# A change to a kernel

A Trainium2 kernel in Tile for eight cores. Each change is traced through the code before it is run; then its result is given, and at the end why.

## The inputs

From the reference program:

~~~python
kernel_name = 'mk_flamingo_gated_d1_seqx_r8_ebb956'
~~~

The reference program's inputs, by name, type and shape, before any split over the cores:

~~~text
x: bfloat16 [32, 100, 128]
ctx_1024: bfloat16 [32, 1444, 128]
g_xattn: bfloat16 [1]
g_ffn: bfloat16 [1]
L0_xattn_Wq: bfloat16 [128, 128]
L0_xattn_Wk: bfloat16 [128, 128]
L0_xattn_Wv: bfloat16 [128, 128]
L0_xattn_Wo: bfloat16 [128, 128]
L0_xattn_bo: bfloat16 [128]
L0_ffn_router_w: bfloat16 [8, 128]
L0_ffn_w1: bfloat16 [8, 128, 256]
L0_ffn_w2: bfloat16 [8, 256, 128]
~~~

## The kernel

This version passes the check below.

~~~python
import numpy as np
from concourse import bass, mybir
F32 = mybir.dt.float32
BF = mybir.dt.bfloat16
ALU = mybir.AluOpType
ACT = mybir.ActivationFunctionType
ENG = mybir.EngineType
CORES = ("core_a", "core_b", "hbm")
NB, T, D, E = 4, 100, 128, 8
NK = 448
def input_shard_spec():
    return {"x": (CORES, None, None), "ctx_1024": (CORES, None, None)}
def kernel(tc, ins, outs):
    nc = tc.nc
    x, ctx, out = ins["x"], ins["ctx_1024"], outs[0]
    SCALE = float(1.0 / np.sqrt(np.float32(8)))
    uid = [0]
    with (
        tc.sbuf_pool(name="sb", bufs=1) as sb,
        tc.psum_pool(name="ps", bufs=1) as ps,
        tc.manual_schedule(engines={ENG.PE, ENG.Activation, ENG.DVE, ENG.Pool, ENG.SP}),
    ):
        def bank(k, shape, dt=F32, nb=1):
            uid[0] += 1
            n = int(np.prod(shape[1:]))
            t = ps.tile(
                [128, nb * (512 if dt == F32 else 1024)], dt, offset=2048 * k, name=f"b{k}_{uid[0]}"
            )
            v = t[0 : shape[0], 0:n]
            if len(shape) == 3:
                v = v.rearrange("p (a b) -> p a b", a=shape[1])
            elif len(shape) == 4:
                v = v.rearrange("p (a b c) -> p a b c", a=shape[1], b=shape[2])
            return v
        def S(shape, dt, nm):
            return sb.tile(shape, dt, name=nm)
        xt = S([T, 2, 2, D], BF, "xt")
        nc.sync.dma_start(
            out=xt[:].rearrange("p h j d -> p h (j d)"),
            in_=x.rearrange("b t d -> (b t d)").rearrange("(h p f) -> p h f", h=2, p=T),
        )
        ct = S([T, NB, D], BF, "ct")
        nc.scalar.dma_start(out=ct[:], in_=ctx[:, 0:T, :].rearrange("b t d -> t b d"))
        wa = {n: S([D, D], BF, "wa" + n) for n in ["Wk", "Wq", "Wv", "Wo"]}
        nc.sync.dma_start(out=wa["Wk"][:], in_=ins["L0_xattn_Wk"][:, :])
        nc.sync.dma_start(out=wa["Wq"][:], in_=ins["L0_xattn_Wq"][:, :])
        nc.scalar.dma_start(out=wa["Wv"][:], in_=ins["L0_xattn_Wv"][:, :])
        nc.sync.dma_start(out=wa["Wo"][:], in_=ins["L0_xattn_Wo"][:, :])
        gs = S([T, 2], BF, "gs")
        nc.sync.dma_start(out=gs[:, 0:1], in_=ins["g_xattn"][:].partition_broadcast(T))
        nc.sync.dma_start(out=gs[:, 1:2], in_=ins["g_ffn"][:].partition_broadcast(T))
        bo = S([T, D], BF, "bo")
        nc.sync.dma_start(out=bo[:], in_=ins["L0_xattn_bo"][:].partition_broadcast(T))
        rw = S([E, D], BF, "rw")
        nc.sync.dma_start(out=rw[:], in_=ins["L0_ffn_router_w"][:, :])
        w1s = S([D, E, 256], BF, "w1s")
        nc.sync.dma_start(out=w1s[:], in_=ins["L0_ffn_w1"].rearrange("e d f -> d e f"))
        w2s = S([128, E, 2, D], BF, "w2s")
        nc.sync.dma_start(
            out=w2s[:].rearrange("p e c d -> p e (c d)"),
            in_=ins["L0_ffn_w2"].rearrange("e (p c) d -> p e (c d)", c=2),
        )
        scr = S([1, 2], F32, "scr")
        nc.vector.memset(scr[:], 0.0)
        nc.scalar.activation(scr[:, 1:2], scr[:, 0:1], ACT.Exp)
        identb = S([128, 128], BF, "identb")
        nc.gpsimd.memset(identb[:], 1.0)
        nc.gpsimd.affine_select(
            identb[:], identb[:], pattern=[[-1, 128]], compare_op=ALU.is_equal, fill=0.0, base=0, channel_multiplier=1
        )
        tri = S([128, 64], BF, "tri")
        nc.vector.memset(tri[:], 1.0)
        for hh in range(2):
            tv = tri[64 * hh : 64 * hh + 64, :]
            nc.gpsimd.affine_select(
                tv, tv, pattern=[[1, 64]], compare_op=ALU.is_ge, fill=0.0, base=0, channel_multiplier=-1
            )
        hm3 = S([128, 4, 4], F32, "hm3")
        nc.vector.memset(hm3[:], 1.0)
        nc.gpsimd.affine_select(
            hm3[:], hm3[:], pattern=[[-32, 4], [-8, 4]], compare_op=ALU.is_ge, fill=0.0, base=0, channel_multiplier=1
        )
        nc.gpsimd.affine_select(
            hm3[:], hm3[:], pattern=[[32, 4], [8, 4]], compare_op=ALU.is_ge, fill=0.0, base=7, channel_multiplier=-1
        )
        mhalf = S([T, 1], F32, "mhalf")
        nc.vector.memset(mhalf[:], -0.5)
        identf = S([128, 128], F32, "identf")
        nc.vector.tensor_copy(identf[:], identb[:])
        hm = S([128, 4], F32, "hm")
        nc.vector.tensor_reduce(
            hm[:], hm3[:].rearrange("p g j -> p j g"), axis=mybir.AxisListType.X, op=ALU.max
        )
        ctT = S([D, NK], BF, "ctT")
        nc.vector.memset(ctT[:, 400:NK], 0.0)
        vx = S([128, 4, 16, 9], BF, "vx")
        nc.vector.memset(vx[:, :, :, 8:9], 1.0)
        pA = [[S([128, 828], BF, f"pA{h}{g}") for g in range(2)] for h in range(2)]
        pB = [[S([128, 288], BF, f"pB{h}{g}") for g in range(2)] for h in range(2)]
        for h in range(2):
            for g in range(2):
                nc.vector.memset(pA[h][g][:, 800:828], 0.0)
        hTs = [S([128, 2, 428], BF, f"hT{i}") for i in range(3)]
        for i in range(3):
            nc.vector.memset(hTs[i][:, :, 400:428], 0.0)
        def ln_stats(src, nm):
            st = S([T, 2, 6], F32, nm + "st")
            mv = S([T, 2, 2], F32, nm + "mv")
            ve = S([T, 2], F32, nm + "ve")
            rs = S([T, 2], F32, nm + "rs")
            for j in range(2):
                nc.vector.bn_stats(st[:, j, :], src[:, j, :])
            for j in range(2):
                nc.vector.bn_aggr(mv[:, j, :], st[:, j, :])
            nc.vector.tensor_scalar(ve[:], mv[:, :, 1], 1e-5, None, ALU.add)
            nc.gpsimd.tensor_tensor(rs[:], ve[:], mhalf[:].to_broadcast([T, 2]), ALU.pow)
            return mv, rs
        def ln_apply(dst, src, mv, rs):
            for j in range(2):
                nc.vector.tensor_scalar(
                    dst[:, j, :], src[:, j, :], mv[:, j, 0:1], rs[:, j : j + 1], ALU.subtract, ALU.mult
                )
        ln1 = [ln_stats(xt[:, h, :, :], f"l1{h}") for h in range(2)]
        pst = bank(0, [128, 4, T], BF)
        for b in range(NB):
            nc.tensor.transpose(pst[:, b, :], ct[:, b, :], identb[0:T, 0:T])
        nc.scalar.copy(ctT[:, 0:400].rearrange("p (b t) -> p b t", b=4), pst)
        pswk = bank(1, [128, D], BF)
        nc.tensor.transpose(pswk, wa["Wk"][:], identb[:])
        WkT = S([128, D], BF, "WkT")
        nc.scalar.copy(WkT[:], pswk)
        psw = bank(2, [128, 3, D], BF)
        for i, n in enumerate(["Wq", "Wv", "Wo"]):
            nc.tensor.transpose(psw[:, i, :], wa[n][:], identb[:])
        wT = S([128, 3, D], BF, "wT")
        nc.scalar.copy(wT[:], psw)
        WqT, WvT, WoT = (wT[:, i, :] for i in range(3))
        psk = bank(3, [128, NK])
        nc.tensor.matmul(psk, WkT[:], ctT[:], start=True, stop=True)
        kT = S([128, NK], BF, "kT")
        nc.scalar.copy(kT[:], psk)
        psv = bank(0, [128, 2, 2, D])
        for hf in range(2):
            for ab in range(2):
                for bi in range(2):
                    k0 = (2 * hf + bi) * T + 64 * ab
                    nc.tensor.matmul(
                        psv[64 * bi : 64 * bi + 64, hf, ab, :], ctT[:, k0 : k0 + 64], WvT, start=True, stop=True
                    )
        qx = S([128, NB, 4, T], BF, "qx")
        xn = [S([T, 2, D], BF, f"xn{h}") for h in range(2)]
        def query(h):
            ln_apply(xn[h], xt[:, h, :, :], *ln1[h])
            px = bank(6, [128, 2, T], BF)
            for j in range(2):
                nc.tensor.transpose(px[:, j, :], xn[h][:, j, :], identb[0:T, 0:T])
            xnT = S([128, 2 * T], BF, f"xnT{h}")
            nc.vector.tensor_copy(xnT[:].rearrange("p (t j) -> p j t", j=2), px)
            psq = bank(7, [128, 2, T])
            nc.tensor.matmul(psq.rearrange("p b t -> p (b t)"), WqT, xnT[:], start=True, stop=True)
            for j in range(4):
                o = qx[:, 2 * h : 2 * h + 2, j, :]
                if j % 2 == 0:
                    nc.vector.tensor_scalar(o, psq, hm[:, j : j + 1], None, ALU.mult)
                else:
                    nc.scalar.mul(o, psq, hm[:, j : j + 1])
        def scores(h, gp, which):
            k = 2 * gp if which == 0 else 4
            uid[0] += 1
            s = ps.tile([128, 2, 512], F32, offset=2048 * k, name=f"s{uid[0]}")
            for gi in range(2):
                g = 2 * gp + gi
                r = slice(32 * g, 32 * g + 32)
                for bi in range(2):
                    b = 2 * h + bi
                    o = slice(64 * bi, 64 * bi + 64)
                    if which == 0:
                        nc.tensor.matmul(
                            s[o, gi, 0:400], kT[r, b * T : b * T + 64],
                            qx[r, b, :, :].rearrange("p j t -> p (j t)"), start=True, stop=True,
                        )
                    else:
                        nc.tensor.matmul(
                            s[o, gi, 0:144], kT[r, b * T + 64 : b * T + 128], qx[r, b, :, 64:T],
                            start=True, stop=True,
                        )
            return s
        def expo(h, gp, which, s):
            n = 400 if which == 0 else 144
            p = (pA if which == 0 else pB)[h][gp]
            nc.scalar.activation(
                p[:, 0 : 2 * n].rearrange("p (g f) -> p g f", g=2), s[:, :, 0:n], ACT.Exp, scale=SCALE
            )
        def mask(h, gp, which):
            m = 64 if which == 0 else 36
            p = (pA if which == 0 else pB)[h][gp]
            n = 800 if which == 0 else 288
            v = p[:, 0:n].rearrange("p (g t) -> p g t", g=8)[:, :, 0:m]
            nc.vector.tensor_tensor(v, v, tri[:, 0:m].unsqueeze(1).to_broadcast([128, 8, m]), ALU.mult)
        def pv(h, gp, y):
            pyf = y
            for ab in range(2):
                for hh in range(8):
                    hd = gp * 8 + hh
                    for bi in range(2):
                        if ab == 0:
                            rr = slice(64 * bi, 64 * bi + 64)
                            nc.tensor.matmul(
                                pyf[:, bi, 9 * hd : 9 * hd + 9],
                                pA[h][gp][rr, hh * T : hh * T + 128],
                                vx[rr, 2 * h, hd, :],
                                start=(hd == 0), stop=False,
                            )
                        else:
                            rr = slice(64 * bi, 64 * bi + 36)
                            nc.tensor.matmul(
                                pyf[64:T, bi, 9 * hd : 9 * hd + 9],
                                pB[h][gp][rr, hh * 36 : hh * 36 + 36],
                                vx[rr, 2 * h + 1, hd, :],
                                start=False, stop=False,
                            )
            if gp == 1:
                for bi in range(2):
                    rr = slice(64 * bi, 64 * bi + 64)
                    nc.tensor.matmul(
                        pyf[:, bi, 144:153], pA[h][0][rr, 0:128], vx[rr, 2 * h, 0, :], start=False, stop=True
                    )
        rD = [S([T, 2, 16], F32, f"rD{h}") for h in range(2)]
        yn = [S([T, 2, D], BF, f"yn{h}") for h in range(2)]
        yT = [S([128, T, 2], BF, f"yT{h}") for h in range(2)]
        x1 = [S([T, 2, D], F32, f"x1{h}") for h in range(2)]
        x2 = [S([T, 2, D], F32, f"x2{h}") for h in range(2)]
        x2T = [S([128, 2, T], BF, f"x2T{h}") for h in range(2)]
        x2F = [S([128, 2, T], F32, f"x2F{h}") for h in range(2)]
        def norm_y(h, pyf):
            v = pyf[0:T, :, 0:144].rearrange("p b (h n) -> p b h n", n=9)
            nc.vector.reciprocal(rD[h][:], v[:, :, :, 8])
            nc.vector.tensor_tensor(
                yn[h][:].rearrange("p b (n d) -> p b n d", d=8), v[:, :, :, 0:8],
                rD[h][:].unsqueeze(3).to_broadcast([T, 2, 16, 8]), ALU.mult,
            )
        def y_T(h, copy):
            p = bank(6, [128, 2, T], BF)
            for bi in range(2):
                nc.tensor.transpose(p[:, bi, :], yn[h][:, bi, :], identb[0:T, 0:T])
            copy(yT[h][:].rearrange("p t j -> p (t j)"), p.rearrange("p b t -> p (b t)"))
        def wo(h):
            p = bank(7, [T, 2, D])
            for j in range(2):
                nc.tensor.matmul(p[:, j, :], yT[h][:, :, j], WoT, start=True, stop=True)
            return p
        def resid(h, p):
            nc.vector.scalar_tensor_tensor(x1[h][:], p, tg[:, 0:1], xb[:, h, :, :], ALU.mult, ALU.add)
        def x2_T(h):
            p = bank(6, [128, 2, T])
            for j in range(2):
                nc.tensor.transpose(p[:, j, :], x2[h][:, j, :], identf[0:T, 0:T])
            nc.scalar.copy(x2T[h][:], p)
            nc.scalar.copy(x2F[h][:], p)
        wg = [S([T, 2, E], F32, f"wg{h}") for h in range(2)]
        def logits(h):
            lg = bank(7, [T, 2, E])
            for j in range(2):
                nc.tensor.matmul(lg[:, j, :], x2F[h][:, j, :], rwT[:], start=True, stop=True)
            return lg
        def router(h, lg):
            ls = S([T, 2, E], F32, f"ls{h}")
            nc.vector.tensor_copy(ls[:], lg)
            m8 = S([T, 2, 8], F32, f"m8{h}")
            for j in range(2):
                nc.vector.max(m8[:, j, :], ls[:, j, :])
            dl = S([T, 2], F32, f"dl{h}")
            nc.vector.tensor_tensor(dl[:], m8[:, :, 0], m8[:, :, 1], ALU.subtract)
            th = S([T, 2], F32, f"th{h}")
            nc.scalar.activation(th[:], dl[:], ACT.Tanh, scale=0.5)
            w = wg[h]
            s = S([T, 2, E], F32, f"s{h}")
            bc = lambda ap: ap.to_broadcast([T, 2, E])
            nc.vector.tensor_tensor(w[:], ls[:], bc(m8[:, :, 0:1]), ALU.is_equal)
            nc.vector.tensor_tensor(s[:], ls[:], bc(m8[:, :, 1:2]), ALU.is_ge)
            tw = S([T, 2], F32, f"tw{h}")
            t2 = S([T, 2], F32, f"t2{h}")
            nc.vector.tensor_scalar(tw[:], th[:], tg[:, 1:2], None, ALU.mult)
            nc.vector.tensor_scalar(t2[:], th[:], nhg[:], phg[:], ALU.mult, ALU.add)
            nc.vector.tensor_tensor(w[:], w[:], bc(tw[:].unsqueeze(2)), ALU.mult)
            nc.vector.tensor_tensor(w[:], w[:], bc(t2[:].unsqueeze(2)), ALU.add)
            nc.vector.tensor_tensor(w[:], w[:], s[:], ALU.mult)
        def mm1(h, ep):
            uid[0] += 1
            p = ps.tile([128, 2, 512], F32, offset=2048 * 2 * (ep % 2), name=f"pH{uid[0]}")
            for ei in range(2):
                for c in range(2):
                    nc.tensor.matmul(
                        p[:, ei, c * 200 : c * 200 + 200],
                        w1s[:, 2 * ep + ei, :].rearrange("p (f c) -> p c f", c=2)[:, c, :],
                        x2T[h][:].rearrange("p j t -> p (j t)"),
                        start=True, stop=True,
                    )
            return p
        def gelu(u, p):
            nc.scalar.activation(hTs[u % 3][:, :, 0:400], p[:, :, 0:400], ACT.Gelu)
        def mm2(u, ep):
            p = bank(4 + u % 2, [128, 2, 2, D])
            for ei in range(2):
                for j in range(2):
                    for c in range(2):
                        o = c * 200 + j * T
                        nc.tensor.matmul(
                            p[:, ei, j, :], hTs[u % 3][:, ei, o : o + 128], w2s[:, 2 * ep + ei, c, :],
                            start=(c == 0), stop=(c == 1),
                        )
            return p
        acc = [S([T, 2, D], F32, f"acc{h}") for h in range(2)]
        ob = [S([T, 256], BF, f"ob{h}") for h in range(2)]
        def comb(h, ep, p):
            for ei in range(2):
                e = 2 * ep + ei
                for j in range(2):
                    src = x1[h] if e == 0 else acc[h]
                    dst = ob[h][:, j * D : j * D + D] if e == E - 1 else acc[h][:, j, :]
                    nc.vector.scalar_tensor_tensor(
                        dst, p[0:T, ei, j, :], wg[h][:, j, e : e + 1], src[:, j, :], ALU.mult, ALU.add
                    )
        every = S([T, 2, 8, 256], BF, "every")
        def send(h):
            ev = every[:, h, :, :]
            with tc.collective(replica_groups=[list(range(8))], shared_outs=[ev], sems=1) as cc:
                (recv,) = cc.sems
                inc = cc.remote_dma_broadcast_einops(ev, ob[h][:], remote_sem=recv, repeat="R p f -> S p R f")
                cc.wait_inc(recv, inc, acquire=[ev])
            dst = out.rearrange("b t d -> (b t d)").rearrange("(r h p f) -> h p r f", r=8, h=2, p=T)
            nc.sync.dma_start(out=dst[h], in_=ev)
        query(0)
        nc.scalar.copy(vx[:, :, :, 0:8], psv.rearrange("p h a (n d) -> p (h a) n d", d=8))
        a00 = scores(0, 0, 0)
        b00 = scores(0, 0, 1)
        expo(0, 0, 0, a00)
        query(1)
        a01 = scores(0, 1, 0)
        expo(0, 0, 1, b00)
        b01 = scores(0, 1, 1)
        mask(0, 0, 0)
        mask(0, 0, 1)
        expo(0, 1, 0, a01)
        expo(0, 1, 1, b01)
        a10 = scores(1, 0, 0)
        b10 = scores(1, 0, 1)
        y0 = ps.tile([128, 2, 512], F32, offset=2048 * 6, name="y0")
        pv(0, 0, y0)
        a11 = scores(1, 1, 0)
        expo(1, 0, 0, a10)
        mask(0, 1, 0)
        mask(0, 1, 1)
        pv(0, 1, y0)
        expo(1, 0, 1, b10)
        b11 = scores(1, 1, 1)
        norm_y(0, y0)
        mask(1, 0, 0)
        mask(1, 0, 1)
        expo(1, 1, 0, a11)
        y_T(0, nc.vector.tensor_copy)
        expo(1, 1, 1, b11)
        tg = S([T, 2], F32, "tg")
        nc.scalar.activation(tg[:], gs[:], ACT.Tanh)
        nc.scalar.activation(scr[:, 1:2], scr[:, 0:1], ACT.Gelu)
        xb = S([T, 2, 2, D], F32, "xb")
        nc.vector.scalar_tensor_tensor(
            xb[:].rearrange("p h j d -> p (h j) d"),
            bo[:].unsqueeze(1).to_broadcast([T, 4, D]), tg[:, 0:1],
            xt[:].rearrange("p h j d -> p (h j) d"), ALU.mult, ALU.add,
        )
        nhg = S([T, 1], F32, "nhg")
        phg = S([T, 1], F32, "phg")
        nc.vector.tensor_scalar(nhg[:], tg[:, 1:2], -0.5, None, ALU.mult)
        nc.vector.tensor_scalar(phg[:], tg[:, 1:2], 0.5, None, ALU.mult)
        o0 = wo(0)
        resid(0, o0)
        y1 = ps.tile([128, 2, 512], F32, offset=2048 * 4, name="y1")
        mask(1, 1, 0)
        mask(1, 1, 1)
        l20 = ln_stats(x1[0], "l20")
        pv(1, 0, y1)
        pv(1, 1, y1)
        norm_y(1, y1)
        psr = bank(7, [128, E], BF)
        nc.tensor.transpose(psr, rw[:], identb[0:E, 0:E])
        rwT = S([D, E], F32, "rwT")
        nc.scalar.copy(rwT[:], psr)
        y_T(1, nc.scalar.copy)
        ln_apply(x2[0], x1[0], *l20)
        o1 = wo(1)
        resid(1, o1)
        x2_T(0)
        l21 = ln_stats(x1[1], "l21")
        units = [(h, ep) for h in range(2) for ep in range(4)]
        pH = {0: mm1(*units[0])}
        lg0 = logits(0)
        pH[1] = mm1(*units[1])
        router(0, lg0)
        ln_apply(x2[1], x1[1], *l21)
        gelu(0, pH[0])
        x2_T(1)
        pW = {}
        for u in range(8):
            if u + 1 < 8:
                gelu(u + 1, pH[u + 1])
            pW[u] = mm2(u, units[u][1])
            if u + 2 < 8:
                pH[u + 2] = mm1(*units[u + 2])
            comb(*units[u], pW[u])
            if u == 0:
                lg1 = logits(1)
                router(1, lg1)
            if u == 3:
                send(0)
        send(1)
~~~

## The check

Each version is built for the chip and then run in the instruction-level simulator with its race detector on. The run must end, and the outputs must be finite and agree with the reference within bounds. A version can fail by a data race, a semaphore race, a deadlock, NaN or inf, wrong values, a read of memory that it has not written, or a refusal by the build. The simulator fills memory that was never written with NaN and refuses most reads of bytes that still belong to an earlier tile. Tile gives a tile its slot at its first write; tiles of one tag take their slots in the order in which the code first writes them, while other ready work may be reordered; a deadlock over slots is found when the kernel is built.

## Change 1, to the kernel above

~~~diff
--- before.py
+++ after.py
@@ -39,13 +39,15 @@
             out=xt[:].rearrange("p h j d -> p h (j d)"),
             in_=x.rearrange("b t d -> (b t d)").rearrange("(h p f) -> p h f", h=2, p=T),
         )
-        ct = S([T, NB, D], BF, "ct")
-        nc.scalar.dma_start(out=ct[:], in_=ctx[:, 0:T, :].rearrange("b t d -> t b d"))
+        ct = S([T, 4, D], BF, "ct")
+        nc.scalar.dma_start(
+            out=ct[:].rearrange("q r d -> q (r d)"),
+            in_=ctx[:, 0:T, :].rearrange("b (p r) d -> b p (r d)", r=4),
+        )
         wa = {n: S([D, D], BF, "wa" + n) for n in ["Wk", "Wq", "Wv", "Wo"]}
         nc.sync.dma_start(out=wa["Wk"][:], in_=ins["L0_xattn_Wk"][:, :])
         nc.sync.dma_start(out=wa["Wq"][:], in_=ins["L0_xattn_Wq"][:, :])
         nc.scalar.dma_start(out=wa["Wv"][:], in_=ins["L0_xattn_Wv"][:, :])
-        nc.sync.dma_start(out=wa["Wo"][:], in_=ins["L0_xattn_Wo"][:, :])
         gs = S([T, 2], BF, "gs")
         nc.sync.dma_start(out=gs[:, 0:1], in_=ins["g_xattn"][:].partition_broadcast(T))
         nc.sync.dma_start(out=gs[:, 1:2], in_=ins["g_ffn"][:].partition_broadcast(T))
@@ -53,6 +55,7 @@
         nc.sync.dma_start(out=bo[:], in_=ins["L0_xattn_bo"][:].partition_broadcast(T))
         rw = S([E, D], BF, "rw")
         nc.sync.dma_start(out=rw[:], in_=ins["L0_ffn_router_w"][:, :])
+        nc.sync.dma_start(out=wa["Wo"][:], in_=ins["L0_xattn_Wo"][:, :])
         w1s = S([D, E, 256], BF, "w1s")
         nc.sync.dma_start(out=w1s[:], in_=ins["L0_ffn_w1"].rearrange("e d f -> d e f"))
         w2s = S([128, E, 2, D], BF, "w2s")
@@ -74,6 +77,13 @@
             tv = tri[64 * hh : 64 * hh + 64, :]
             nc.gpsimd.affine_select(
                 tv, tv, pattern=[[1, 64]], compare_op=ALU.is_ge, fill=0.0, base=0, channel_multiplier=-1
+            )
+        ntri = S([128, 36], BF, "ntri")
+        nc.vector.memset(ntri[:], 0.0)
+        for hh in range(2):
+            tv = ntri[64 * hh : 64 * hh + 64, :]
+            nc.gpsimd.affine_select(
+                tv, tv, pattern=[[1, 36]], compare_op=ALU.is_ge, fill=-1e30, base=0, channel_multiplier=-1
             )
         hm3 = S([128, 4, 4], F32, "hm3")
         nc.vector.memset(hm3[:], 1.0)
@@ -122,24 +132,42 @@
                 )
         ln1 = [ln_stats(xt[:, h, :, :], f"l1{h}") for h in range(2)]
         pst = bank(0, [128, 4, T], BF)
-        for b in range(NB):
-            nc.tensor.transpose(pst[:, b, :], ct[:, b, :], identb[0:T, 0:T])
-        nc.scalar.copy(ctT[:, 0:400].rearrange("p (b t) -> p b t", b=4), pst)
-        pswk = bank(1, [128, D], BF)
-        nc.tensor.transpose(pswk, wa["Wk"][:], identb[:])
-        WkT = S([128, D], BF, "WkT")
-        nc.scalar.copy(WkT[:], pswk)
-        psw = bank(2, [128, 3, D], BF)
-        for i, n in enumerate(["Wq", "Wv", "Wo"]):
-            nc.tensor.transpose(psw[:, i, :], wa[n][:], identb[:])
-        wT = S([128, 3, D], BF, "wT")
-        nc.scalar.copy(wT[:], psw)
-        WqT, WvT, WoT = (wT[:, i, :] for i in range(3))
-        psk = bank(3, [128, NK])
-        nc.tensor.matmul(psk, WkT[:], ctT[:], start=True, stop=True)
+        for r in range(4):
+            nc.tensor.transpose(pst[:, r, :], ct[:, r, :], identb[0:T, 0:T])
+        nc.scalar.copy(
+            ctT[:, 0:400].rearrange("p (b q r) -> p r b q", b=4, r=4), pst.rearrange("p r (b q) -> p r b q", b=4)
+        )
+        def wtrans(n, k, eng):
+            p = bank(k, [128, D], BF)
+            nc.tensor.transpose(p, wa[n][:], identb[:])
+            w = S([128, D], BF, n + "T")
+            eng(w[:], p)
+            return w[:]
+        WkT = wtrans("Wk", 1, nc.scalar.copy)
+        WqT = wtrans("Wq", 2, nc.scalar.copy)
+        psk = bank(4, [128, NK])
+        nc.tensor.matmul(psk, WkT, ctT[:], start=True, stop=True)
         kT = S([128, NK], BF, "kT")
         nc.scalar.copy(kT[:], psk)
-        psv = bank(0, [128, 2, 2, D])
+        WvT = wtrans("Wv", 3, nc.scalar.copy)
+        qx = [S([128, 2, 4, T], BF, f"qx{h}") for h in range(2)]
+        xn = [S([T, 2, D], BF, f"xn{h}") for h in range(2)]
+        def query_T(h, copy):
+            px = bank(6, [128, 2, T], BF)
+            for j in range(2):
+                nc.tensor.transpose(px[:, j, :], xn[h][:, j, :], identb[0:T, 0:T])
+            xnT = S([128, 2 * T], BF, f"xnT{h}")
+            copy(xnT[:].rearrange("p (t j) -> p j t", j=2), px)
+            return xnT
+        def q_mm(xnT, k):
+            psq = bank(k, [128, 2, T])
+            nc.tensor.matmul(psq.rearrange("p b t -> p (b t)"), WqT, xnT[:], start=True, stop=True)
+            return psq
+        ln_apply(xn[0], xt[:, 0, :, :], *ln1[0])
+        xnT0 = query_T(0, nc.vector.tensor_copy)
+        q0a = q_mm(xnT0, 7)
+        q0b = q_mm(xnT0, 2)
+        psv = bank(5, [128, 2, 2, D])
         for hf in range(2):
             for ab in range(2):
                 for bi in range(2):
@@ -147,42 +175,41 @@
                     nc.tensor.matmul(
                         psv[64 * bi : 64 * bi + 64, hf, ab, :], ctT[:, k0 : k0 + 64], WvT, start=True, stop=True
                     )
-        qx = S([128, NB, 4, T], BF, "qx")
-        xn = [S([T, 2, D], BF, f"xn{h}") for h in range(2)]
-        def query(h):
-            ln_apply(xn[h], xt[:, h, :, :], *ln1[h])
-            px = bank(6, [128, 2, T], BF)
-            for j in range(2):
-                nc.tensor.transpose(px[:, j, :], xn[h][:, j, :], identb[0:T, 0:T])
-            xnT = S([128, 2 * T], BF, f"xnT{h}")
-            nc.vector.tensor_copy(xnT[:].rearrange("p (t j) -> p j t", j=2), px)
-            psq = bank(7, [128, 2, T])
-            nc.tensor.matmul(psq.rearrange("p b t -> p (b t)"), WqT, xnT[:], start=True, stop=True)
-            for j in range(4):
-                o = qx[:, 2 * h : 2 * h + 2, j, :]
-                if j % 2 == 0:
-                    nc.vector.tensor_scalar(o, psq, hm[:, j : j + 1], None, ALU.mult)
-                else:
-                    nc.scalar.mul(o, psq, hm[:, j : j + 1])
-        def scores(h, gp, which):
-            k = 2 * gp if which == 0 else 4
+        for i in range(2):
+            nc.vector.tensor_scalar(qx[0][:, :, i, :], q0a, hm[:, i : i + 1], None, ALU.mult)
+        for i in range(2, 4):
+            nc.scalar.mul(qx[0][:, :, i, :], q0b, hm[:, i : i + 1])
+        tg = S([T, 2], F32, "tg")
+        nc.scalar.activation(tg[:], gs[:], ACT.Tanh)
+        nc.scalar.copy(vx[:, :, :, 0:8], psv.rearrange("p h a (n d) -> p (h a) n d", d=8))
+        def stile(k):
             uid[0] += 1
-            s = ps.tile([128, 2, 512], F32, offset=2048 * k, name=f"s{uid[0]}")
+            return ps.tile([128, 2, 512], F32, offset=2048 * k, name=f"s{uid[0]}")
+        def scores(h, gp, which, k):
+            s = stile(k)
+            for gi in range(2):
+                g = 2 * gp + gi
+                r = slice(32 * g, 32 * g + 32)
+                if which == 1:
+                    nc.tensor.matmul(
+                        s[:, gi, 0:144].rearrange("p (j t) -> p j t", j=4), identb[:],
+                        ntri[:].unsqueeze(1).to_broadcast([128, 4, 36]), start=True, stop=False,
+                    )
             for gi in range(2):
                 g = 2 * gp + gi
                 r = slice(32 * g, 32 * g + 32)
                 for bi in range(2):
-                    b = 2 * h + bi
+                    k0 = (2 * h + bi) * T
                     o = slice(64 * bi, 64 * bi + 64)
                     if which == 0:
                         nc.tensor.matmul(
-                            s[o, gi, 0:400], kT[r, b * T : b * T + 64],
-                            qx[r, b, :, :].rearrange("p j t -> p (j t)"), start=True, stop=True,
+                            s[o, gi, 0:400], kT[r, k0 : k0 + 64],
+                            qx[h][r, bi, :, :].rearrange("p j t -> p (j t)"), start=True, stop=True,
                         )
                     else:
                         nc.tensor.matmul(
-                            s[o, gi, 0:144], kT[r, b * T + 64 : b * T + 128], qx[r, b, :, 64:T],
-                            start=True, stop=True,
+                            s[o, gi, 0:144], kT[r, k0 + 64 : k0 + 128], qx[h][r, bi, :, 64:T],
+                            start=False, stop=True,
                         )
             return s
         def expo(h, gp, which, s):
@@ -191,103 +218,99 @@
             nc.scalar.activation(
                 p[:, 0 : 2 * n].rearrange("p (g f) -> p g f", g=2), s[:, :, 0:n], ACT.Exp, scale=SCALE
             )
-        def mask(h, gp, which):
-            m = 64 if which == 0 else 36
-            p = (pA if which == 0 else pB)[h][gp]
-            n = 800 if which == 0 else 288
-            v = p[:, 0:n].rearrange("p (g t) -> p g t", g=8)[:, :, 0:m]
-            nc.vector.tensor_tensor(v, v, tri[:, 0:m].unsqueeze(1).to_broadcast([128, 8, m]), ALU.mult)
-        def pv(h, gp, y):
-            pyf = y
-            for ab in range(2):
-                for hh in range(8):
-                    hd = gp * 8 + hh
-                    for bi in range(2):
-                        if ab == 0:
-                            rr = slice(64 * bi, 64 * bi + 64)
-                            nc.tensor.matmul(
-                                pyf[:, bi, 9 * hd : 9 * hd + 9],
-                                pA[h][gp][rr, hh * T : hh * T + 128],
-                                vx[rr, 2 * h, hd, :],
-                                start=(hd == 0), stop=False,
-                            )
-                        else:
-                            rr = slice(64 * bi, 64 * bi + 36)
-                            nc.tensor.matmul(
-                                pyf[64:T, bi, 9 * hd : 9 * hd + 9],
-                                pB[h][gp][rr, hh * 36 : hh * 36 + 36],
-                                vx[rr, 2 * h + 1, hd, :],
-                                start=False, stop=False,
-                            )
-            if gp == 1:
+        def mask(h, gp):
+            v = pA[h][gp][:, 0:800].rearrange("p (g t) -> p g t", g=8)[:, :, 0:64]
+            nc.vector.tensor_tensor(v, v, tri[:].unsqueeze(1).to_broadcast([128, 8, 64]), ALU.mult)
+        def pv(h, gp, ab, y):
+            for hh in range(8):
+                hd = gp * 8 + hh
                 for bi in range(2):
-                    rr = slice(64 * bi, 64 * bi + 64)
-                    nc.tensor.matmul(
-                        pyf[:, bi, 144:153], pA[h][0][rr, 0:128], vx[rr, 2 * h, 0, :], start=False, stop=True
-                    )
-        rD = [S([T, 2, 16], F32, f"rD{h}") for h in range(2)]
+                    if ab == 0:
+                        rr = slice(64 * bi, 64 * bi + 64)
+                        nc.tensor.matmul(
+                            y[:, bi, 9 * hd : 9 * hd + 9], pA[h][gp][rr, hh * T : hh * T + 128],
+                            vx[rr, 2 * h, hd, :], start=(hd == 0), stop=False,
+                        )
+                    else:
+                        rr = slice(64 * bi, 64 * bi + 36)
+                        nc.tensor.matmul(
+                            y[64:T, bi, 9 * hd : 9 * hd + 9], pB[h][gp][rr, hh * 36 : hh * 36 + 36],
+                            vx[rr, 2 * h + 1, hd, :], start=False, stop=False,
+                        )
+        def pv_close(h, y):
+            for bi in range(2):
+                rr = slice(64 * bi, 64 * bi + 64)
+                nc.tensor.matmul(
+                    y[:, bi, 144:153], pA[h][0][rr, 0:128], vx[rr, 2 * h, 0, :], start=False, stop=True
+                )
+        rD = S([T, 2, 2, 16], F32, "rD")
         yn = [S([T, 2, D], BF, f"yn{h}") for h in range(2)]
         yT = [S([128, T, 2], BF, f"yT{h}") for h in range(2)]
         x1 = [S([T, 2, D], F32, f"x1{h}") for h in range(2)]
-        x2 = [S([T, 2, D], F32, f"x2{h}") for h in range(2)]
+        x2 = [S([T, 2, D], BF, f"x2{h}") for h in range(2)]
         x2T = [S([128, 2, T], BF, f"x2T{h}") for h in range(2)]
-        x2F = [S([128, 2, T], F32, f"x2F{h}") for h in range(2)]
+        x1F = [S([128, 2, T], F32, f"x1F{h}") for h in range(2)]
         def norm_y(h, pyf):
             v = pyf[0:T, :, 0:144].rearrange("p b (h n) -> p b h n", n=9)
-            nc.vector.reciprocal(rD[h][:], v[:, :, :, 8])
+            nc.vector.reciprocal(rD[:, h, :, :], v[:, :, :, 8])
             nc.vector.tensor_tensor(
                 yn[h][:].rearrange("p b (n d) -> p b n d", d=8), v[:, :, :, 0:8],
-                rD[h][:].unsqueeze(3).to_broadcast([T, 2, 16, 8]), ALU.mult,
-            )
-        def y_T(h, copy):
-            p = bank(6, [128, 2, T], BF)
+                rD[:, h, :, :].unsqueeze(3).to_broadcast([T, 2, 16, 8]), ALU.mult,
+            )
+        def y_T(h, k, copy):
+            p = bank(k, [128, 2, T], BF)
             for bi in range(2):
                 nc.tensor.transpose(p[:, bi, :], yn[h][:, bi, :], identb[0:T, 0:T])
             copy(yT[h][:].rearrange("p t j -> p (t j)"), p.rearrange("p b t -> p (b t)"))
-        def wo(h):
-            p = bank(7, [T, 2, D])
+        def wo(h, k):
+            p = bank(k, [T, 2, D])
             for j in range(2):
                 nc.tensor.matmul(p[:, j, :], yT[h][:, :, j], WoT, start=True, stop=True)
             return p
         def resid(h, p):
             nc.vector.scalar_tensor_tensor(x1[h][:], p, tg[:, 0:1], xb[:, h, :, :], ALU.mult, ALU.add)
-        def x2_T(h):
-            p = bank(6, [128, 2, T])
-            for j in range(2):
-                nc.tensor.transpose(p[:, j, :], x2[h][:, j, :], identf[0:T, 0:T])
-            nc.scalar.copy(x2T[h][:], p)
-            nc.scalar.copy(x2F[h][:], p)
+        def x1_T(h, k, copy):
+            p = bank(k, [128, 2, T])
+            for j in range(2):
+                nc.tensor.transpose(p[:, j, :], x1[h][:, j, :], identf[0:T, 0:T])
+            copy(x1F[h][:], p)
+        def x2_T(h, k, copy):
+            p = bank(k, [128, 2, T], BF)
+            for j in range(2):
+                nc.tensor.transpose(p[:, j, :], x2[h][:, j, :], identb[0:T, 0:T])
+            copy(x2T[h][:], p)
         wg = [S([T, 2, E], F32, f"wg{h}") for h in range(2)]
-        def logits(h):
-            lg = bank(7, [T, 2, E])
-            for j in range(2):
-                nc.tensor.matmul(lg[:, j, :], x2F[h][:, j, :], rwT[:], start=True, stop=True)
+        rt = [dict(
+            ls=S([T, 2, E], F32, f"ls{h}"), m8=S([T, 2, 8], F32, f"m8{h}"), dl=S([T, 2], F32, f"dl{h}"),
+            th=S([T, 2], F32, f"th{h}"), s=S([T, 2, E], F32, f"s{h}"), q=S([T, 2, E], F32, f"q{h}"),
+        ) for h in range(2)]
+        bc = lambda ap: ap.to_broadcast([T, 2, E])
+        def logits(h, k):
+            lg = bank(k, [T, 2, E])
+            for j in range(2):
+                nc.tensor.matmul(lg[:, j, :], x1F[h][:, j, :], rwT[:], start=True, stop=True)
             return lg
-        def router(h, lg):
-            ls = S([T, 2, E], F32, f"ls{h}")
-            nc.vector.tensor_copy(ls[:], lg)
-            m8 = S([T, 2, 8], F32, f"m8{h}")
-            for j in range(2):
-                nc.vector.max(m8[:, j, :], ls[:, j, :])
-            dl = S([T, 2], F32, f"dl{h}")
-            nc.vector.tensor_tensor(dl[:], m8[:, :, 0], m8[:, :, 1], ALU.subtract)
-            th = S([T, 2], F32, f"th{h}")
-            nc.scalar.activation(th[:], dl[:], ACT.Tanh, scale=0.5)
-            w = wg[h]
-            s = S([T, 2, E], F32, f"s{h}")
-            bc = lambda ap: ap.to_broadcast([T, 2, E])
-            nc.vector.tensor_tensor(w[:], ls[:], bc(m8[:, :, 0:1]), ALU.is_equal)
-            nc.vector.tensor_tensor(s[:], ls[:], bc(m8[:, :, 1:2]), ALU.is_ge)
-            tw = S([T, 2], F32, f"tw{h}")
-            t2 = S([T, 2], F32, f"t2{h}")
-            nc.vector.tensor_scalar(tw[:], th[:], tg[:, 1:2], None, ALU.mult)
-            nc.vector.tensor_scalar(t2[:], th[:], nhg[:], phg[:], ALU.mult, ALU.add)
-            nc.vector.tensor_tensor(w[:], w[:], bc(tw[:].unsqueeze(2)), ALU.mult)
-            nc.vector.tensor_tensor(w[:], w[:], bc(t2[:].unsqueeze(2)), ALU.add)
-            nc.vector.tensor_tensor(w[:], w[:], s[:], ALU.mult)
+        def router_a(h, lg, rs):
+            r = rt[h]
+            nc.vector.tensor_tensor(r["ls"][:], lg, bc(rs[:].unsqueeze(2)), ALU.mult)
+            for j in range(2):
+                nc.vector.max(r["m8"][:, j, :], r["ls"][:, j, :])
+            nc.vector.tensor_tensor(r["dl"][:], r["m8"][:, :, 0], r["m8"][:, :, 1], ALU.subtract)
+            nc.vector.tensor_tensor(r["q"][:], r["ls"][:], bc(r["m8"][:, :, 0:1]), ALU.is_equal)
+            nc.vector.tensor_tensor(r["s"][:], r["ls"][:], bc(r["m8"][:, :, 1:2]), ALU.is_ge)
+        def router_b(h):
+            r = rt[h]
+            nc.scalar.activation(r["th"][:], r["dl"][:], ACT.Tanh, scale=0.5)
+            nc.vector.tensor_scalar(r["s"][:], r["s"][:], phg[:], None, ALU.mult)
+            nc.vector.scalar_tensor_tensor(r["q"][:], r["q"][:], tg[:, 1:2], r["s"][:], ALU.mult, ALU.subtract)
+        def router_c(h):
+            r = rt[h]
+            for j in range(2):
+                nc.vector.scalar_tensor_tensor(
+                    wg[h][:, j, :], r["q"][:, j, :], r["th"][:, j : j + 1], r["s"][:, j, :], ALU.mult, ALU.add
+                )
         def mm1(h, ep):
-            uid[0] += 1
-            p = ps.tile([128, 2, 512], F32, offset=2048 * 2 * (ep % 2), name=f"pH{uid[0]}")
+            p = stile(2 * (ep % 2))
             for ei in range(2):
                 for c in range(2):
                     nc.tensor.matmul(
@@ -310,16 +333,28 @@
                             start=(c == 0), stop=(c == 1),
                         )
             return p
-        acc = [S([T, 2, D], F32, f"acc{h}") for h in range(2)]
+        prod = [S([T, 2, 2, D], BF, f"prod{i}") for i in range(3)]
+        accx = [S([T, 2, D], F32, f"accx{h}") for h in range(2)]
         ob = [S([T, 256], BF, f"ob{h}") for h in range(2)]
-        def comb(h, ep, p):
+        def comb(u, h, ep, p):
+            w = wg[h][:, :, 2 * ep : 2 * ep + 2].rearrange("p j e -> p e j").unsqueeze(3)
+            nc.vector.tensor_tensor(prod[u % 3][:], p[0:T], w.to_broadcast([T, 2, 2, D]), ALU.mult)
+        def acc(u, ep, pa):
             for ei in range(2):
-                e = 2 * ep + ei
+                nc.tensor.matmul(
+                    pa[:], identb[0:T, :], prod[u % 3][:, ei, :, :].rearrange("p j d -> p (j d)"),
+                    start=(ep == 0 and ei == 0), stop=(ep == 2 and ei == 1),
+                )
+        def comb_last(h, p, pa):
+            nc.vector.tensor_tensor(
+                accx[h][:], x1[h][:], pa[0:T].rearrange("p (j d) -> p j d", j=2), ALU.add
+            )
+            for ei in range(2):
+                e = 6 + ei
                 for j in range(2):
-                    src = x1[h] if e == 0 else acc[h]
-                    dst = ob[h][:, j * D : j * D + D] if e == E - 1 else acc[h][:, j, :]
+                    dst = ob[h][:, j * D : j * D + D] if e == E - 1 else accx[h][:, j, :]
                     nc.vector.scalar_tensor_tensor(
-                        dst, p[0:T, ei, j, :], wg[h][:, j, e : e + 1], src[:, j, :], ALU.mult, ALU.add
+                        dst, p[0:T, ei, j, :], wg[h][:, j, e : e + 1], accx[h][:, j, :], ALU.mult, ALU.add
                     )
         every = S([T, 2, 8, 256], BF, "every")
         def send(h):
@@ -330,87 +365,115 @@
                 cc.wait_inc(recv, inc, acquire=[ev])
             dst = out.rearrange("b t d -> (b t d)").rearrange("(r h p f) -> h p r f", r=8, h=2, p=T)
             nc.sync.dma_start(out=dst[h], in_=ev)
-        query(0)
-        nc.scalar.copy(vx[:, :, :, 0:8], psv.rearrange("p h a (n d) -> p (h a) n d", d=8))
-        a00 = scores(0, 0, 0)
-        b00 = scores(0, 0, 1)
+        a00 = scores(0, 0, 0, 0)
+        nc.gpsimd.tensor_scalar(xn[1][:, 0, :], xt[:, 1, 0, :], ln1[1][0][:, 0, 0:1], ln1[1][1][:, 0:1], ALU.subtract, ALU.mult)
+        nc.gpsimd.tensor_scalar(xn[1][:, 1, :], xt[:, 1, 1, :], ln1[1][0][:, 1, 0:1], ln1[1][1][:, 1:2], ALU.subtract, ALU.mult)
         expo(0, 0, 0, a00)
-        query(1)
-        a01 = scores(0, 1, 0)
+        xnT1 = query_T(1, nc.vector.tensor_copy)
+        a01 = scores(0, 1, 0, 2)
+        expo(0, 1, 0, a01)
+        q1 = q_mm(xnT1, 7)
+        qs1 = S([128, 2, T], BF, "qs1")
+        nc.vector.tensor_copy(qs1[:], q1)
+        b00 = scores(0, 0, 1, 4)
         expo(0, 0, 1, b00)
-        b01 = scores(0, 1, 1)
-        mask(0, 0, 0)
-        mask(0, 0, 1)
-        expo(0, 1, 0, a01)
+        for i in range(4):
+            nc.vector.tensor_scalar(qx[1][:, :, i, :], qs1[:], hm[:, i : i + 1], None, ALU.mult)
+        bt = S([T, D], F32, "bt")
+        xb = S([T, 2, 2, D], F32, "xb")
+        nc.gpsimd.tensor_scalar(bt[:], bo[:], tg[:, 0:1], None, ALU.mult)
+        nc.gpsimd.tensor_tensor(
+            xb[:].rearrange("p h j d -> p (h j) d"), bt[:].unsqueeze(1).to_broadcast([T, 4, D]),
+            xt[:].rearrange("p h j d -> p (h j) d"), ALU.add,
+        )
+        b01 = scores(0, 1, 1, 0)
         expo(0, 1, 1, b01)
-        a10 = scores(1, 0, 0)
-        b10 = scores(1, 0, 1)
-        y0 = ps.tile([128, 2, 512], F32, offset=2048 * 6, name="y0")
-        pv(0, 0, y0)
-        a11 = scores(1, 1, 0)
+        mask(0, 0)
+        y0 = stile(6)
+        pv(0, 0, 0, y0)
+        mask(0, 1)
+        a10 = scores(1, 0, 0, 2)
         expo(1, 0, 0, a10)
-        mask(0, 1, 0)
-        mask(0, 1, 1)
-        pv(0, 1, y0)
+        pv(0, 1, 0, y0)
+        pv(0, 0, 1, y0)
+        a11 = scores(1, 1, 0, 4)
+        expo(1, 1, 0, a11)
+        pv(0, 1, 1, y0)
+        pv_close(0, y0)
+        rst = S([E, 6], F32, "rst")
+        rmv = S([E, 2], F32, "rmv")
+        rwc = S([E, D], F32, "rwc")
+        nc.vector.bn_stats(rst[:], rw[:])
+        nc.vector.bn_aggr(rmv[:], rst[:])
+        nc.vector.tensor_scalar(rwc[:], rw[:], rmv[:, 0:1], None, ALU.subtract)
+        phg = S([T, 1], F32, "phg")
+        nc.vector.tensor_scalar(phg[:], tg[:, 1:2], 0.5, None, ALU.mult)
+        norm_y(0, y0)
+        b10 = scores(1, 0, 1, 0)
         expo(1, 0, 1, b10)
-        b11 = scores(1, 1, 1)
-        norm_y(0, y0)
-        mask(1, 0, 0)
-        mask(1, 0, 1)
-        expo(1, 1, 0, a11)
-        y_T(0, nc.vector.tensor_copy)
+        b11 = scores(1, 1, 1, 2)
         expo(1, 1, 1, b11)
-        tg = S([T, 2], F32, "tg")
-        nc.scalar.activation(tg[:], gs[:], ACT.Tanh)
-        nc.scalar.activation(scr[:, 1:2], scr[:, 0:1], ACT.Gelu)
-        xb = S([T, 2, 2, D], F32, "xb")
-        nc.vector.scalar_tensor_tensor(
-            xb[:].rearrange("p h j d -> p (h j) d"),
-            bo[:].unsqueeze(1).to_broadcast([T, 4, D]), tg[:, 0:1],
-            xt[:].rearrange("p h j d -> p (h j) d"), ALU.mult, ALU.add,
-        )
-        nhg = S([T, 1], F32, "nhg")
-        phg = S([T, 1], F32, "phg")
-        nc.vector.tensor_scalar(nhg[:], tg[:, 1:2], -0.5, None, ALU.mult)
-        nc.vector.tensor_scalar(phg[:], tg[:, 1:2], 0.5, None, ALU.mult)
-        o0 = wo(0)
+        mask(1, 0)
+        WoT = wtrans("Wo", 0, nc.vector.tensor_copy)
+        y_T(0, 6, nc.vector.tensor_copy)
+        mask(1, 1)
+        o0 = wo(0, 7)
         resid(0, o0)
-        y1 = ps.tile([128, 2, 512], F32, offset=2048 * 4, name="y1")
-        mask(1, 1, 0)
-        mask(1, 1, 1)
-        l20 = ln_stats(x1[0], "l20")
-        pv(1, 0, y1)
-        pv(1, 1, y1)
-        norm_y(1, y1)
-        psr = bank(7, [128, E], BF)
-        nc.tensor.transpose(psr, rw[:], identb[0:E, 0:E])
+        y1 = stile(4)
+        pv(1, 0, 0, y1)
+        pv(1, 1, 0, y1)
+        psr = bank(1, [128, E])
+        nc.tensor.transpose(psr, rwc[:], identf[0:E, 0:E])
         rwT = S([D, E], F32, "rwT")
         nc.scalar.copy(rwT[:], psr)
-        y_T(1, nc.scalar.copy)
+        nc.scalar.activation(scr[:, 1:2], scr[:, 0:1], ACT.Gelu)
+        x1_T(0, 6, nc.scalar.copy)
+        l20 = ln_stats(x1[0], "l20")
+        pv(1, 0, 1, y1)
+        pv(1, 1, 1, y1)
+        pv_close(1, y1)
+        norm_y(1, y1)
+        lg0 = logits(0, 7)
         ln_apply(x2[0], x1[0], *l20)
-        o1 = wo(1)
+        x2_T(0, 6, nc.scalar.copy)
+        units = [(h, ep) for h in range(2) for ep in range(4)]
+        y_T(1, 4, nc.vector.tensor_copy)
+        router_a(0, lg0, l20[1])
+        o1 = wo(1, 5)
         resid(1, o1)
-        x2_T(0)
+        pH = {0: mm1(*units[0])}
+        gelu(0, pH[0])
+        router_b(0)
+        pH[1] = mm1(*units[1])
+        router_c(0)
+        x1_T(1, 7, nc.vector.tensor_copy)
         l21 = ln_stats(x1[1], "l21")
-        units = [(h, ep) for h in range(2) for ep in range(4)]
-        pH = {0: mm1(*units[0])}
-        lg0 = logits(0)
-        pH[1] = mm1(*units[1])
-        router(0, lg0)
-        ln_apply(x2[1], x1[1], *l21)
-        gelu(0, pH[0])
-        x2_T(1)
+        gelu(1, pH[1])
         pW = {}
+        pa = {}
         for u in range(8):
-            if u + 1 < 8:
+            h, ep = units[u]
+            if u > 0 and u + 1 < 8:
                 gelu(u + 1, pH[u + 1])
-            pW[u] = mm2(u, units[u][1])
+            pW[u] = mm2(u, ep)
             if u + 2 < 8:
                 pH[u + 2] = mm1(*units[u + 2])
-            comb(*units[u], pW[u])
+            if ep < 3:
+                comb(u, h, ep, pW[u])
+                if ep == 0:
+                    uid[0] += 1
+                    pa[h] = ps.tile([128, 256], F32, offset=2048 * (6 + h), name=f"pa{h}")
+                acc(u, ep, pa[h])
+            else:
+                comb_last(h, pW[u], pa[h])
             if u == 0:
-                lg1 = logits(1)
-                router(1, lg1)
+                lg1 = logits(1, 7)
+                ln_apply(x2[1], x1[1], *l21)
+                x2_T(1, 7, nc.vector.tensor_copy)
+            if u == 1:
+                router_a(1, lg1, l21[1])
+                router_b(1)
+                router_c(1)
             if u == 3:
                 send(0)
         send(1)
~~~

### Trace

1. Hunks in order.
 - `ct` is loaded as `[(b p), r d]`, with 25 partitions per batch and 4 rows each.
 - The `Wo` load moves behind `rw`.
 - New `ntri` [128,36] holds 0 or -1e30.
 - The `pst` transposes run over `r`, and the copy reorders into `ctT`.
 - `wtrans` puts Wk, Wq, Wv in banks 1, 2, 3. `psk` moves to bank 4 and `psv` to bank 5.
 - The query is split: `q0a` in bank 7, `q0b` in bank 2, `qx` per half.
 - `tg` moves earlier.
 - `scores` takes a bank `k`, and its tail part adds `ntri` by matmul. `mask` covers only `pA`.
 - `pv` is split by `ab`, and `pv_close` is separate.
 - Logits come from `x1F` and centred `rwc`. The router is split into a, b, c.
 - `comb` writes `prod`, `acc` sums it in `pa` (bank 6+h), and `comb_last` ends.
 - The main sequence is reordered, and bank arguments become explicit.

2. `ct`: does the layout agree? Partition q = 25b+p and column r hold row 4p+r of batch b. The copy sends `pst[:, r, 25b+q]` to `ctT` column 100b+4q+r, which is that row. The DMA has out [100,512] and in [4,25,512]. Both have 51,200 elements in the same order, but the dimension counts differ. No printed line shows whether `dma_start` flattens them, and the Trainium skill does not say. This is a small refusal risk.

3. `Wo`: is it read before it lands? Its first reader is `WoT = wtrans("Wo", 0, nc.vector.tensor_copy)`, long after the load in code order, on the tracked tile `wa["Wo"]`. `wo` resolves `WoT` when called, after that assignment. Closed.

4. `ntri`: for half 0, `t - p >= 0` keeps 0 and otherwise fills -1e30; the second half repeats it. Partitions 36..63 are always filled, so `Exp` gives 0 there. The matmul through `identb` writes all four quadrants over columns 0..143 with `start=True`. The later two matmuls per `gi`, `start=False`, write 64 partitions each onto bits that are set, so they add. This matches the PSUM page's rule. -1e30 times one plus zeros is finite, so there is no NaN.

5. Early banks, in code order.
 - Bank 0: `pst`, copied, then `a00` (banks 0,1) after `WkT` is copied from bank 1.
 - Bank 2: the Wq transpose is copied, then `q0b` is read by two `nc.scalar.mul`, then `a01` (2,3) after `WvT` is copied.
 - Banks 4,5: `psk` is copied and `psv` copied into `vx`, then `b00`.
 - Banks 6,7: the px tiles are copied; `q0a` is read by DVE, then `q1` is read by `qs1`, then `y0`.
 
 Every last read stands before the next tile's first write.

6. Middle banks.
 - `b01` (0,1) follows expo of `a00`; `a10` (2,3) follows expo of `a01`; `a11` (4,5) follows expo of `b00`.
 - `b10` (0,1) follows expo of `b01`; `b11` (2,3) follows expo of `a10`.
 - The Wo transpose (0) and `psr` (1) follow expo of `b10`.
 - `y_T(0,6)` and `wo(0,7)` follow `norm_y(0, y0)`. `y1` (4,5) follows expo of `a11`.
 - `x1_T(0,6)` follows the yT copy. `lg0` in bank 7 follows `resid(0, o0)`. `x2_T(0,6)` follows the x1F copy.
 - `y_T(1,4)` and `wo(1,5)` follow `norm_y(1, y1)`.
 - `x1_T(1,7)` follows `router_a(0, lg0, ...)`, the reader of `lg0`.
 
 All are ordered.

7. PV: is a partial sum cleared? Only `start=(hd == 0)` with `ab == 0` clears, once per bank, in the group's first matmul. The `ab == 1` writes to `y[64:T]` come later onto set bits. The widest A slice ends at 700+128 = 828, and its tail is memset. `pB` needs no DVE mask, because step 4 made its entries zero. Closed.

8. Operands. The added GpSimd instructions read `ntri`, `xt`, `ln1`, `bo`, `tg`, `bt`, all SBUF. No instruction of `router_a` or `comb_last` takes more than one PSUM input. `acc` uses `identb[0:T, :]` as 100×128 against `prod` 100×256, output 1 KiB inside one bank. No illegal operand appears.

9. Router arithmetic. Centring `rw` over d removes the mean of x1, and multiplying by rs gives the normalised logits. With s = 0.5g·ge and q = g·eq − s, `router_c` gives 0.5g(1+th) for the best and 0.5g(1−th) for the second. This agrees with the old formula.

10. Loop, u = 0: gelu(1) was already issued; mm2 goes to bank 4, mm1 of unit 2 to banks 0,1, comb to `prod[0]`, and `pa[0]` to bank 6 after the x2T copy. Then:
 - `lg1 = logits(1, 7)` makes a tile over the whole of bank 7, written by PE.
 - `ln_apply(x2[1], x1[1], *l21)` runs on DVE.
 - `x2_T(1, 7, nc.vector.tensor_copy)` makes a second tile over the same 2048 bytes; PE writes it and DVE copies it.

 Has `lg1` been read by then? Its only reader is `router_a(1, lg1, l21[1])` under `if u == 1`, one trip later. So bank 7 is given to a new tile while `lg1` still has a reader to come. Both tiles are full-bank ([128,512] F32 and [128,1024] BF at offset 14336), so there is no disjoint part.

11. Following that: the transposes into the new tile must wait until `lg1` is released, and a release depends on all of a tile's accessors, `router_a(1)` included. `router_a(1)` is on DVE, behind the DVE `tensor_copy` of `x2_T(1, 7, ...)`, which waits for those transposes. DVE is in order, and `manual_schedule` names both engines, so nothing moves `router_a` forward. The ring is PE transpose → release of `lg1` → `router_a` → DVE copy → PE transpose. It closes on every schedule. If the builder instead did not hold the transpose for the release, `router_a` would read bytes of another tile.

12. Later trips. At u = 3, `comb_last` reads `pa[0]` after `stop` at ep 2, then `send(0)`. At u = 4, `pa[1]` takes bank 7. `prod[u % 3]` is reused at u = 4 (slot 1, last used at u = 1) after `acc` of u = 1. At u = 7 the last comb writes `ob[1]`. Nothing further is found.

13. Weighing. The bank 7 reuse at u = 0 is certain. It should appear as a cycle over PSUM space found at build. A read of another tile's bytes is the second possibility, and the DMA shape of step 2 a remote third. The forecast is a deadlock.

Verdict before the run: it deadlocks (chance of passing: 4 in 100).

### Result

The version deadlocked.

~~~text
concourse.bass_interp.DeadlockException: Deadlock detected!
Tile b7_38_616 (needed by I-617, InstMatmult from kernel.py::280) is waiting for a slot of tag 'offset=14336 bytes=2048 bufs=1 align_bytes=32' of pool 'ps' (bufs=1); all of that tag's slots are held by b7_37_611.
If the tiles on a line above must be live at the same time, raise bufs= for their tag or give some of them another tag.
If tiles on the same bytes must be live at the same time, give one of them other bytes, for example with offset= or a larger ring window.
Core 0, ins I-618, InstMatmult from kernel.py::280 deadlocked waiting for instruction I-617, InstMatmult from kernel.py::280 to start in instruction I-618
Core 0, ins I-619, InstTensorCopy from kernel.py::281 deadlocked waiting for instruction I-617, InstMatmult from kernel.py::280 to complete in instruction I-619
Core 0, ins I-619, InstTensorCopy from kernel.py::281 deadlocked waiting for instruction I-618, InstMatmult from kernel.py::280 to complete in instruction I-619
Core 0, ins I-622, InstMatmult from kernel.py::331 deadlocked waiting for instruction I-618, InstMatmult from kernel.py::280 to start in instruction I-622
Core 0, ins I-623, InstMatmult from kernel.py::331 deadlocked waiting for instruction I-622, InstMatmult from kernel.py::331 to start in instruction I-623
Core 0, ins I-624, InstMatmult from kernel.py::331 deadlocked waiting for instruction I-623, InstMatmult from kernel.py::331 to start in instruction I-624
Core 0, ins I-626, InstMatmult from kernel.py::331 deadlocked waiting for instruction I-623, InstMatmult from concourse/kernel
~~~

## Trying a fix

Steps 10 and 11 found this fault: `b7_37_611` is `lg1`, and `b7_38_616`, needed by I-617, is the tile of `x2_T(1, 7, ...)`. A repair must place `router_a(1)` before that tile's transposes; at u = 0 the other banks are taken.

~~~diff
--- before.py
+++ after.py
@@ -469,8 +469,8 @@
             if u == 0:
                 lg1 = logits(1, 7)
+                router_a(1, lg1, l21[1])
                 ln_apply(x2[1], x1[1], *l21)
                 x2_T(1, 7, nc.vector.tensor_copy)
             if u == 1:
-                router_a(1, lg1, l21[1])
                 router_b(1)
                 router_c(1)
~~~

`router_a(1)` now reads `lg1` on DVE before `x2_T(1, 7, ...)` takes bank 7, and it needs only the logits and `l21`, both already issued. `pa[1]` takes bank 7 at u = 4, after the copy into `x2T[1]`. No tile or byte is added. What remains is a fault hidden behind the deadlock, most likely in values: `x2` and `prod` are now BF16. The bank walk shows no second cycle, so a pass is likely. Chance of passing: 87 in 100.

The patched version passed the check.

The run confirms that with `router_a(1)` ahead of `x2_T(1, 7, ...)` the deadlock is gone and the values hold; the patched version was not run on a chip. It cures the fault. In the text before the patch, "at u = 0 the other banks are taken" is false: bank 5 is free after `resid(1, o1)` until `mm2(1)`. So "A repair must place `router_a(1)` before that tile's transposes" is too strict: placing `x2_T(1, ...)` in bank 5 is another way to break the ring, untested. Given up is only the order that the change wrote, with `router_a(1)` behind `x2_T(1, 7, ...)`; the transposes had to wait for the read of `lg1` in both versions.

## Why change 1 failed

The deciding rule is that a tile placed by offset over another's bytes waits for the last use of the tile written earlier, so that use must not stand behind the wait on an in-order engine. It comes from the message and the code. In the starting kernel, `router(1, lg1)` followed `logits(1)` directly, and `x2_T(1)` used bank 6 before the loop.

On a chip. The build stops while the instructions are being ordered, so no program exists and nothing reaches a chip.

The trace in hindsight. The forecast was right, and by the real cause: steps 10 and 11 decided it, and they hold.

Step 2's doubt, the DMA shapes [100,512] against [4,25,512], is settled by the patched version, which keeps that load and passes. Step 11's alternative, a read of another tile's bytes, did not occur. The pass shows no second fault behind the deadlock.

To carry over. When a tile is placed over the bytes of an earlier tile that still has a use to come, check that this use does not depend, through data or through an engine's order, on work that waits for the new tile. Placing the use before the new tile's first write is one way, and giving the new tile free bytes is another.
